# A change to a kernel

A Trainium2 kernel in Tile. Each change is traced through the code before it is run; then its result is given, and at the end why.

## The kernel

This version passes the check below.

~~~python
import math
from contextlib import ExitStack
import concourse.bass as bass
import concourse.tile as tile
from concourse import mybir
from concourse._compat import with_exitstack
from concourse.masks import make_identity
F32 = mybir.dt.float32
F32R = mybir.dt.float32r
AF = mybir.ActivationFunctionType
ALU = mybir.AluOpType
AX = mybir.AxisListType
P = 128
HD = 16
HP = 32
KS = 4 * HD
HG = 4
EPS_LN = 1e-5
EPS = 1e-6
Q_B = 128.0
ROPE_BASE = 10000.0
TWO_PI_HI = 6.28125
TWO_PI_LO = 2.0 * math.pi - 6.28125
ROUND = 1.5 * 2.0**23
SIN_MAX = 3.1415925
@with_exitstack
def xattn_ffn(
    ctx: ExitStack,
    tc: tile.TileContext,
    x: bass.AP,
    ctxT: bass.AP,
    pos: bass.AP,
    wq: bass.AP,
    wkv: bass.AP,
    wout: bass.AP,
    bout: bass.AP,
    wfcT: bass.AP,
    wprojT: bass.AP,
    out: bass.AP,
):
    nc = tc.nc
    B, S, D = x.shape
    C = ctxT.shape[1]
    F = wfcT.shape[1]
    NT = S // P
    NTT = B * NT
    KD, KC, KF = D // P, C // P, F // P
    NH = D // HD
    NG = NH // HG
    NS = 4
    NU = NT * HG // 2
    LEAD = 12
    NES = 4
    VS = HD + 1
    FB = F // 512
    PSUM = bass.MemoryType.PSUM
    const = ctx.enter_context(tc.tile_pool(name="const", bufs=1))
    big = ctx.enter_context(tc.tile_pool(name="big", bufs=1))
    small = ctx.enter_context(tc.tile_pool(name="small", bufs=4))
    dram = ctx.enter_context(tc.tile_pool(name="dram", bufs=1, space=bass.MemoryType.DRAM))
    x_sb = big.tile([P, NTT, D], F32, name="x_sb")
    wq_sb = big.tile([P, KD, D], F32, name="wq_sb", tag="w0")
    wkv_sb = big.tile([P, KC, 2 * D], F32, name="wkv_sb", tag="w1")
    wout_sb = big.tile([P, KD, D], F32, name="wout_sb")
    bout_sb = const.tile([P, D], F32, name="bout_sb")
    wfc_d = dram.tile([D, F], F32, name="wfc_d")
    wproj_d = dram.tile([F, D], F32, name="wproj_d")
    q_st = big.tile([P, NS, 2, S], F32R, name="q_st", tag="w2")
    k_st = big.tile([P, NS, 2, S], F32R, name="k_st", tag="w3")
    q_d = [dram.tile([4 * D, S], F32, name=f"q_d{b}") for b in range(B)]
    k_d = [dram.tile([4 * D, S], F32, name=f"k_d{b}") for b in range(B)]
    av_d = [dram.tile([NG * P, S], F32, name=f"av_d{b}") for b in range(B)]
    rden_d = [dram.tile([NH, S], F32, name=f"rden_d{b}") for b in range(B)]
    trig_d = [dram.tile([P, 2, S], F32, name=f"trig_d{b}") for b in range(B)]
    attn = ExitStack()
    apool = attn.enter_context(tc.tile_pool(name="apool", bufs=2))
    ps_s = attn.enter_context(tc.tile_pool(name="ps_s", bufs=3, space=PSUM))
    ps_v = attn.enter_context(tc.tile_pool(name="ps_v", bufs=1, space=PSUM))
    ps_t = attn.enter_context(tc.tile_pool(name="ps_t", bufs=1, space=PSUM))
    ordered = {
        mybir.EngineType.PE,
        mybir.EngineType.DVE,
        mybir.EngineType.Activation,
        mybir.EngineType.SP,
    }
    order = tc.manual_schedule(engines=ordered)
    order.__enter__()
    def load_x(b, t0=0, n=NT):
        nc.sync.dma_start(
            x_sb[:, b * NT + t0 : b * NT + t0 + n, :],
            x[b, t0 * P : (t0 + n) * P, :].rearrange("(t p) d -> p t d", p=P),
        )
    ctx_tiles = {}
    def load_ctx(b):
        ctx_tiles[b] = apool.tile([P, KC, S], F32, name=f"c_sb{b}", tag="c_sb", bufs=1)
        nc.sync.dma_start(ctx_tiles[b], ctxT[b].rearrange("(k p) s -> p k s", p=P))
    def load_columns(dst, w, c0, c1):
        nc.sync.dma_start(dst[:, :, c0:c1], w[:, c0:c1].rearrange("(k p) n -> p k n", p=P))
    def load_pos(b):
        p = apool.tile([P, S], F32, name=f"pos{b}", tag="wch", bufs=3)
        nc.sync.dma_start(
            p, pos[:, b * S : (b + 1) * S].unsqueeze(0).to_broadcast([P // 2, 2, S])
        )
        return p
    posb = [load_pos(0)]
    load_x(0, 0, 2)
    load_x(0, 2, 2)
    load_columns(wq_sb, wq, 0, P)
    load_ctx(0)
    load_columns(wkv_sb, wkv, 0, P)
    load_columns(wq_sb, wq, P, D)
    load_columns(wkv_sb, wkv, P, 2 * D)
    nc.sync.dma_start(bout_sb, bout.to_broadcast([P, D]))
    ident = const.tile([P, P], F32, name="ident")
    make_identity(nc, ident)
    ones = const.tile([P, P], F32, name="ones")
    nc.gpsimd.memset(ones, 1.0)
    mhalf = const.tile([P, NT], F32, name="mhalf")
    nc.gpsimd.memset(mhalf, -0.5)
    col = const.tile([P, 2], F32, name="col")
    for n in range(2):
        row = apool.tile([P, P], F32, name=f"row{n}", tag="avs")
        if n == 0:
            r3 = row.rearrange("p (h i a) -> p h i a", i=4, a=2)
            for i in range(4):
                nc.gpsimd.memset(r3[:, :, i, :], ROPE_BASE ** (-i / 4.0))
        else:
            r3 = row.rearrange("p (h j r) -> p h j r", j=2, r=HD // 2)
            for j in range(2):
                nc.gpsimd.memset(r3[:, :, j, :], 2.0 * j - 1.0)
        nc.vector.tensor_tensor(row, row, ident, ALU.mult)
        nc.vector.tensor_reduce(col[:, n : n + 1], row, AX.X, ALU.add)
    mparts = []
    for i in range(2):
        mp = apool.tile([P, NT, P], F32, name=f"mparts{i}", tag=f"mparts{i}", bufs=1)
        nc.gpsimd.memset(mp, 0.0)
        mparts.append(mp)
    sel_col = const.tile([P, 2], F32, name="sel_col")
    nc.vector.tensor_reduce(
        sel_col,
        ident.rearrange("p (h c) -> p h c", h=2)[:, :, 0:4].rearrange(
            "p h (l r) -> p r h l", r=2
        ),
        AX.XY,
        ALU.add,
    )
    sel = const.tile([P, 2, P], F32R, name="sel")
    for r in range(2):
        nc.vector.tensor_scalar(sel[:, r, :], ones, sel_col[:, r : r + 1], None, ALU.mult)
    VW = NH * VS + HD
    va = []
    for i in range(2):
        va_i = apool.tile([P, NT, VW], F32, name=f"va{i}", tag=f"va{i}", bufs=1)
        nc.gpsimd.memset(va_i, 1.0)
        va.append(va_i)
    def rstd(var, scale, eps, n, name):
        r = small.tile([P, n], F32, name=name, tag=f"rstd{n}")
        nc.gpsimd.tensor_scalar(r, var, scale, eps, ALU.mult, ALU.add)
        nc.gpsimd.tensor_tensor(r, r, mhalf[:, :n], ALU.pow)
        return r
    trig = big.tile([P, 2, 2, S], F32, name="trig", tag="w5")
    def trig_table(b, pb, e):
        ang = apool.tile([P, 2, S], F32, name=f"ang{b}", tag="es", bufs=NES)
        e.tensor_scalar(ang[:, 0, :], pb, col[:, 0:1], math.pi / 2, ALU.mult, ALU.add)
        e.tensor_scalar(ang[:, 1, :], pb, col[:, 0:1], col[:, 1:2], ALU.mult, ALU.mult)
        for n in range(2):
            a = ang[:, n, :]
            turns = apool.tile([P, S], F32, name=f"turns{b}_{n}", tag="avs")
            e.tensor_scalar(turns, a, 0.5 / math.pi, ROUND, ALU.mult, ALU.add)
            e.tensor_scalar(turns, turns, ROUND, None, ALU.subtract)
            for part in (TWO_PI_HI, TWO_PI_LO):
                if e is nc.vector:
                    e.scalar_tensor_tensor(a, turns, -part, a, ALU.mult, ALU.add)
                else:
                    turn = apool.tile([P, S], F32, name=f"turn{b}_{n}_{part}", tag="low", bufs=1)
                    e.tensor_scalar(turn, turns, part, None, ALU.mult)
                    e.tensor_tensor(a, a, turn, ALU.subtract)
            e.tensor_scalar(a, a, SIN_MAX, -SIN_MAX, ALU.min, ALU.max)
        return ang
    def trig_sin(b, ang):
        if b == 0:
            nc.scalar.activation(trig[:, 0, :, :], ang, AF.Sin)
        else:
            nc.scalar.activation(ang, ang, AF.Sin)
            nc.sync.dma_start(trig_d[b], ang)
    def load_trig(b):
        nc.sync.dma_start(trig[:, b % 2, :, :], trig_d[b])
    prologue = [True]
    later = {}
    def put_off(s, f):
        later.setdefault(s, []).append(f)
    def bank(name):
        if prologue[0]:
            return ps_s.tile([P, 2, S], F32, name=name, tag="s")[:, 0, :]
        return ps_t.tile([P, S], F32, name=name, tag="t")
    norms = {}
    def norm1(b, t):
        if t == 0:
            norms[b] = [small.tile([P, NT, 2], F32, name=f"mv1_{b}", tag="mv1")]
        mv = norms[b][0]
        st = small.tile([P, 6], F32, name=f"st1_{b}_{t}", tag="st1")
        nc.vector.bn_stats(st, x_sb[:, b * NT + t, :])
        nc.vector.bn_aggr(mv[:, t, :], st)
        if t == NT - 1:
            norms[b].append(rstd(mv[:, :, 1], 1.0, EPS_LN, NT, f"r1_{b}"))
    xh, xT = {}, {}
    def normed(b, t):
        tt = b * NT + t
        mv, r = norms[b]
        xh[b, t] = apool.tile([P, D], F32, name=f"xh{tt}", tag="xh")
        nc.vector.tensor_scalar(
            xh[b, t], x_sb[:, tt, :], mv[:, t, 0:1], r[:, t : t + 1], ALU.subtract, ALU.mult
        )
        nc.gpsimd.tensor_tensor(x_sb[:, tt, :], x_sb[:, tt, :], bout_sb, ALU.add)
    def tokens(b, t, s):
        if t == 0:
            xT[b] = big.tile([P, KD, S], F32, name=f"xT{b}", tag="w4")
        tp = bank(f"xtp{b}_{t}")
        for k in range(KD):
            nc.tensor.transpose(
                tp[:, k * P : (k + 1) * P], xh[b, t][:, k * P : (k + 1) * P], ident
            )
        put_off(
            s + 1,
            lambda: nc.scalar.copy(
                xT[b][:, :, t * P : (t + 1) * P], tp.rearrange("p (k n) -> p k n", k=KD)
            ),
        )
    SWAP = [(p // HD) * HD + (p + HD // 2) % HD for p in range(32)]
    def heads(b, n, what, s):
        name = f"{what}{b}_{n}"
        p = bank(f"{what}p{b}_{n}")
        src, w, kk = (xT[b], wq_sb, KD) if what == "q" else (ctx_tiles[b], wkv_sb, KC)
        for k in range(kk):
            nc.tensor.matmul(
                p, w[:, k, n * P : (n + 1) * P], src[:, k, :], start=k == 0, stop=k == kk - 1
            )
        e = nc.vector if prologue[0] else nc.gpsimd
        rot = apool.tile([P, S], F32, name=f"rot_{name}", tag="rot")
        oth = apool.tile([P, S], F32, name=f"oth_{name}", tag="oth")
        high = apool.tile([P, S], F32R, name=f"sh_{name}", tag="sh")
        low = apool.tile([P, S], F32, name=f"sl_{name}", tag="sl")
        dst = (q_d if what == "q" else k_d)[b][n * 4 * P : (n + 1) * 4 * P, :]
        rows = dst.rearrange("(p k) s -> k p s", k=4)
        def turn():
            nc.scalar.copy(rot, p)
            nc.vector.stream_shuffle(oth, p, SWAP)
            e.tensor_tensor(oth, oth, trig[:, b % 2, 1, :], ALU.mult)
            e.tensor_tensor(rot, rot, trig[:, b % 2, 0, :], ALU.mult)
            e.tensor_tensor(rot, rot, oth, ALU.add)
        def split():
            nc.scalar.copy(high, rot)
            e.tensor_tensor(low, rot, high.bitcast(F32), ALU.subtract)
        def store(part, blocks):
            for i in blocks:
                nc.sync.dma_start(rows[i], part)
        hs, ls = ((0, 2), (1, 3)) if what == "q" else ((0, 1), (2, 3))
        put_off(s + 1, turn)
        put_off(s + 4, split)
        put_off(s + 5, lambda: store(high.bitcast(F32), hs))
        put_off(s + 6, lambda: store(low, ls))
    def values(b, t, s):
        p = bank(f"vp{b}_{t}")
        for k in range(KC):
            nc.tensor.matmul(
                p,
                ctx_tiles[b][:, k, t * P : (t + 1) * P],
                wkv_sb[:, k, D : 2 * D],
                start=k == 0,
                stop=k == KC - 1,
            )
        put_off(
            s + 1,
            lambda: nc.scalar.copy(
                va[b % 2][:, t, 0 : NH * VS].rearrange("p (h d) -> p h d", d=VS)[:, :, 0:HD],
                p.rearrange("p (h d) -> p h d", d=HD),
            ),
        )
    def load_stacks(i):
        b, g = divmod(i, NG)
        r0 = g * HG * KS
        for st, d in ((k_st, k_d), (q_st, q_d)):
            nc.sync.dma_start(
                st[:, i % NS, :, :].bitcast(F32),
                d[b][r0 : r0 + HG * KS, :].rearrange("(r p) s -> p r s", p=P),
            )
    half_rows = [slice(h * KS, (h + 1) * KS) for h in range(2)]
    mx = {}
    mrows = {}
    def logits(i, u):
        t, r = divmod(u, 2)
        lp = ps_s.tile([P, 2, S], F32, name=f"lp{i}_{u}", tag="s")
        for h, rows in enumerate(half_rows):
            nc.tensor.matmul(
                lp[:, h, :],
                q_st[rows, i % NS, r, t * P : (t + 1) * P],
                k_st[rows, i % NS, r, :],
                start=True,
                stop=True,
            )
        return lp
    def maxima(i, u, lp):
        t, r = divmod(u, 2)
        if u == 0:
            mx[i] = small.tile([P, NT, 2, 2], F32, name=f"mx{i}", tag="mx")
        nc.vector.tensor_reduce(mx[i][:, t, :, r], lp, AX.X, ALU.max, negate=True)
        if u == NU - 1:
            mp = mparts[i % 2].rearrange("p t (h c) -> p t h c", h=2)
            high = mp[:, :, :, 0:2]
            nc.vector.tensor_copy(high.bitcast(F32R), mx[i])
            nc.vector.tensor_tensor(
                mp[:, :, :, 2:4].bitcast(F32R), mx[i], high, ALU.subtract
            )
    def place_maxima(i, s):
        tp = bank(f"mtp{i}")
        for t in range(NT):
            nc.tensor.transpose(tp[:, t * P : (t + 1) * P], mparts[i % 2][:, t, :], ident)
        def post():
            mrows[i] = apool.tile([P, S], F32R, name=f"mrows{i}", tag="mrows")
            nc.scalar.copy(mrows[i], tp)
        put_off(s + 1, post)
    def exponentials(i, u):
        c, r = divmod(u, 2)
        sp = ps_s.tile([P, 2, S], F32, name=f"sp{i}_{u}", tag="s")
        for h, rows in enumerate(half_rows):
            nc.tensor.matmul(
                sp[:, h, :],
                k_st[rows, i % NS, r, c * P : (c + 1) * P],
                q_st[rows, i % NS, r, :],
                start=True,
                stop=False,
            )
        for h, rows in enumerate(half_rows):
            nc.tensor.matmul(
                sp[:, h, :], sel[rows, r, :], mrows[i][rows, :], start=False, stop=True
            )
        es = apool.tile([P, 2, S], F32, name=f"es{i}_{u}", tag="es", bufs=NES)
        nc.scalar.activation(es, sp, AF.Exp, scale=1.0 / math.sqrt(HD))
        return es
    def weigh(i, c, es, av):
        b, g = divmod(i, NG)
        for r in range(2):
            for h in range(2):
                j = 2 * r + h
                v0 = (g * HG + j) * VS
                nc.tensor.matmul(
                    av[j * HP : (j + 1) * HP, :],
                    va[b % 2][:, c, v0 : v0 + HP],
                    es[r][:, h, :],
                    start=c == 0,
                    stop=c == NT - 1,
                )
    aT = {}
    def attended(i, av, s):
        b, g = divmod(i, NG)
        n = g // 2
        avs = apool.tile([P, S], F32, name=f"avs{i}", tag="avs")
        nc.scalar.copy(avs, av)
        nc.sync.dma_start(av_d[b][g * P : (g + 1) * P, :], avs)
        if g == 0:
            aT[b] = big.tile([P, KD, S], F32, name=f"aT{b}", tag="aT", bufs=2)
        if g % 2 == 0:
            return
        rows = av_d[b][n * 2 * P : (n + 1) * 2 * P, :].rearrange("(h r) s -> h r s", r=HP)
        W = 2 * HG * S // P
        den = small.tile([P, W], F32, name=f"den{i}", tag="den", bufs=2)
        rec = rden_d[b][n * 2 * HG : (n + 1) * 2 * HG, :]
        def fetch():
            nc.sync.dma_start(den, rows[:, HD, :].rearrange("h (q w) -> h q w", w=W))
            nc.sync.dma_start(aT[b][:, n, :], rows[:, 0:HD, :])
        def invert():
            nc.vector.reciprocal(den, den)
            nc.sync.dma_start(rec.rearrange("h (q w) -> (h q) w", w=W), den)
        def spread():
            rb = big.tile([P, S], F32, name=f"rb{i}", tag="rb")
            nc.sync.dma_start(rb, rec.unsqueeze(1).to_broadcast([2 * HG, HD, S]))
            nc.gpsimd.tensor_tensor(aT[b][:, n, :], aT[b][:, n, :], rb, ALU.mult)
        put_off(s + 2, fetch)
        put_off(s + 5, invert)
        put_off(s + 7, spread)
    def projected(b, t, p):
        for k in range(KD):
            nc.tensor.matmul(
                p,
                aT[b][:, k, t * P : (t + 1) * P],
                wout_sb[:, k, :],
                start=k == 0,
                stop=k == KD - 1,
            )
        tt = b * NT + t
        return lambda: nc.vector.tensor_tensor(x_sb[:, tt, :], p, x_sb[:, tt, :], ALU.add)
    NW = F // P
    wsums = const.tile([P, 2 * NW], F32, name="wsums")
    gam_fc = const.tile([P, 3], F32, name="gam_fc")
    gam_pr = const.tile([P, 3], F32, name="gam_pr")
    def chunk(c):
        if c < NW:
            k, n = divmod(c, FB)
            rows, cols = slice(k * P, (k + 1) * P), slice(n * 512, (n + 1) * 512)
            return wfcT[rows, cols], wfc_d[rows, cols], gam_fc
        rows = slice((c - NW) * P, (c - NW + 1) * P)
        return wprojT[rows, :], wproj_d[rows, :], gam_pr
    def sum_chunk(c, s):
        w = apool.tile([P, D], F32, name=f"wm{c}", tag="wch", bufs=3)
        nc.sync.dma_start(w, chunk(c)[0])
        put_off(
            s + 6,
            lambda: nc.vector.tensor_reduce(
                wsums[:, c : c + 1], w, AX.X, ALU.add, apply_absolute_value=True
            ),
        )
    def sign_chunk(c, s):
        w = apool.tile([P, D], F32, name=f"ws{c}", tag="wch", bufs=3)
        src, dst, gam = chunk(c)
        nc.sync.dma_start(w, src)
        low = apool.tile([P, D], F32, name=f"low{c}", tag="low", bufs=1)
        nc.gpsimd.tensor_scalar(low, w, gam[:, 2:3], None, ALU.is_lt)
        nc.gpsimd.tensor_scalar(w, w, gam[:, 1:2], None, ALU.is_gt)
        nc.gpsimd.tensor_tensor(w, w, low, ALU.subtract)
        put_off(s + 6, lambda: nc.sync.dma_start(dst, w))
    def mean_abs(layer, gam, s):
        total = small.tile([P, 1], F32, name=f"total{layer}", tag="total")
        nc.vector.tensor_reduce(
            total, wsums[:, layer * NW : (layer + 1) * NW], AX.X, ALU.add
        )
        gp = bank(f"gp{layer}")
        nc.tensor.matmul(gp[:, 0:1], ones, total, start=True, stop=True)
        def post():
            nc.vector.tensor_scalar(gam[:, 0:1], gp[:, 0:1], 1.0 / (F * D), None, ALU.mult)
            nc.vector.tensor_scalar(gam[:, 1:2], gam[:, 0:1], EPS, 0.5, ALU.add, ALU.mult)
            nc.vector.tensor_scalar(gam[:, 2:3], gam[:, 1:2], -1.0, None, ALU.mult)
        put_off(s + 1, post)
    n_groups = B * NG
    def run(s):
        for f in later.pop(s, []):
            f()
    for t in range(NT):
        norm1(0, t)
    for b in range(1, B):
        posb.append(load_pos(b))
    trig_sin(0, trig_table(0, posb[0], nc.vector))
    normed(0, 0)
    normed(0, 1)
    s0 = -1000
    steps = [
        lambda s: heads(0, 0, "k", s),
        lambda s: tokens(0, 0, s),
        lambda s: tokens(0, 1, s),
        lambda s: tokens(0, 2, s),
        lambda s: tokens(0, 3, s),
        None,
        lambda s: heads(0, 0, "q", s),
        lambda s: values(0, 0, s),
        lambda s: values(0, 1, s),
        lambda s: heads(0, 1, "k", s),
        lambda s: values(0, 2, s),
        lambda s: values(0, 3, s),
        lambda s: heads(0, 1, "q", s),
    ]
    for n, step in enumerate(steps):
        run(s0)
        if step:
            step(s0)
        if n in (1, 2):
            normed(0, n + 1)
        s0 += 1
    angs = [trig_table(b, posb[b], nc.vector if b < 3 else nc.gpsimd) for b in range(1, B)]
    for n in range(4):
        run(s0)
        s0 += 1
    load_stacks(0)
    load_x(1)
    for n in range(4):
        run(s0)
        s0 += 1
    assert not later
    for i in range(1, 4):
        load_stacks(i)
    nc.sync.dma_start(wout_sb, wout.rearrange("(k p) n -> p k n", p=P))
    lps = {}
    for n in range(LEAD + 2):
        if n < LEAD:
            lps[n] = logits(*divmod(n, NU))
        if n > 0 and n - 1 < LEAD:
            maxima(*divmod(n - 1, NU), lps.pop(n - 1))
        if n == NU + 1:
            place_maxima(0, 0)
            run(1)
    for b in range(1, B):
        trig_sin(b, angs[b - 1])
    prologue[0] = False
    av, es = {}, {}
    for s in range(n_groups * NU + 3):
        i, u = divmod(s, NU)
        b, g = divmod(i, NG)
        on = i < n_groups
        run(s)
        if u == 2 and i > 0:
            attended(i - 1, av.pop(i - 1), s)
        if on:
            if u == 3 and 4 <= i + 3 < n_groups:
                load_stacks(i + 3)
            es[u] = exponentials(i, u)
        ahead = divmod(s + LEAD, NU)
        if ahead[0] < n_groups:
            lp = logits(*ahead)
            maxima(*ahead, lp)
        if on and b + 1 < B:
            if g == 2 and u < NT:
                norm1(b + 1, u)
            if g == 3 and u in (0, 2, 3, 5):
                normed(b + 1, (0, None, 1, 2, None, 3)[u])
        if u % 2:
            j, c = (i, (u - 3) // 2) if u > 1 else (i - 1, NT - 1)
            if 0 <= j < n_groups:
                if c == 0:
                    av[j] = ps_v.tile([P, S], F32, name=f"av{j}", tag="v")
                weigh(j, c, (es[2 * c], es[2 * c + 1]), av[j])
        if not on:
            continue
        if i == 0 and u == 0:
            load_x(2)
        if i == 1 and u == 0:
            load_x(3)
        if g == 3 and u == 0 and b + 1 < B:
            load_trig(b + 1)
            load_ctx(b + 1)
        if u in (2, 6):
            c = 2 * i + u // 4
            if c < 2 * NW:
                sum_chunk(c, s)
            c -= 18
            if 0 <= c < 2 * NW:
                sign_chunk(c, s)
        if u == 5 and i + 1 < n_groups:
            place_maxima(i + 1, s)
        elif u == 6 and i == 8:
            mean_abs(0, gam_fc, s)
        elif u == 6 and i == 16:
            mean_abs(1, gam_pr, s)
        elif g in (0, 2) and u in (0, 2):
            heads(b, 2 + g // 2, "kq"[u // 2], s)
        elif g in (4, 6) and u in (0, 2) and b + 1 < B:
            heads(b + 1, (g - 4) // 2, "kq"[u // 2], s)
        elif g == 3 and u in (1, 3, 4, 6) and b + 1 < B:
            tokens(b + 1, (None, 0, None, 1, 2, None, 3)[u], s)
        elif g in (5, 7) and u in (1, 3) and b + 1 < B:
            values(b + 1, g - 5 + u // 2, s)
        elif b > 0 and (g, u) in ((1, 6), (1, 7), (3, 7), (5, 7)):
            t = ((1, 6), (1, 7), (3, 7), (5, 7)).index((g, u))
            put_off(s + 1, projected(b - 1, t, bank(f"op{b - 1}_{t}")))
        if b == B - 1 and g == 4 and u == 0:
            wfc_sb = []
            for k, tag in enumerate(("w0", "w1", "w4", "w5")):
                wfc_sb.append(big.tile([P, F], F32R, name=f"wfc{k}", tag=tag))
                nc.sync.dma_start(wfc_sb[k].bitcast(F32), wfc_d[k * P : (k + 1) * P, :])
    wproj_sb = []
    for i in range(2):
        w = big.tile([P, KF // 2, D], F32R, name=f"wproj{i}", tag=f"w{2 + i}")
        r0 = i * (F // 2)
        nc.sync.dma_start(
            w.bitcast(F32), wproj_d[r0 : r0 + F // 2, :].rearrange("(k p) n -> p k n", p=P)
        )
        wproj_sb.append(w)
    for s in sorted(later):
        run(s)
    order.__exit__(None, None, None)
    attn.close()
    fpool = ctx.enter_context(tc.tile_pool(name="fpool", bufs=2))
    ps_x = ctx.enter_context(tc.tile_pool(name="ps_x", bufs=2, space=PSUM))
    ps_h = ctx.enter_context(tc.tile_pool(name="ps_h", bufs=4, space=PSUM))
    ps_o = ctx.enter_context(tc.tile_pool(name="ps_o", bufs=2, space=PSUM))
    def center(dst, src, mean):
        nc.vector.tensor_scalar(dst, src, mean, None, ALU.subtract)
    def greatest(x, name):
        size = small.tile([P, 3], F32, name=f"size_{name}", tag="size")
        nc.vector.tensor_reduce(size[:, 0:1], x, AX.X, ALU.max, apply_absolute_value=True)
        for i, sign in ((1, 1.0), (2, -1.0)):
            nc.vector.tensor_scalar(
                size[:, i : i + 1], size[:, 0:1], sign * (Q_B - EPS) / Q_B, None, ALU.mult
            )
        return size
    def clip(x, size):
        nc.vector.tensor_scalar(x, x, size[:, 1:2], size[:, 2:3], ALU.min, ALU.max)
    def factor(var, scale, eps, gam, name):
        r = rstd(var, scale, eps, 1, f"r_{name}")
        f = small.tile([P, 1], F32, name=f"f_{name}", tag=f"f_{name[0]}")
        nc.gpsimd.tensor_tensor(f, r, gam[:, 0:1], ALU.mult)
        return f
    def high_part(tp, name, tag):
        high = fpool.tile([P, 4, P], F32R, name=f"{tag}h_{name}", tag=f"{tag}h")
        nc.scalar.copy(high, tp)
        return high
    def low_part(tp, high, name, tag):
        low = fpool.tile([P, 4, P], F32R, name=f"{tag}l_{name}", tag=f"{tag}l")
        nc.vector.tensor_tensor(low, tp, high.bitcast(F32), ALU.subtract)
        return low
    def transposed(src, name):
        tp = ps_x.tile([P, 4, P], F32, name=f"tp_{name}", tag="x")
        for k in range(4):
            nc.tensor.transpose(tp[:, k, :], src[:, k * P : (k + 1) * P], ident)
        return tp
    mv1, f1, dtp, dT = {}, {}, {}, {}
    h, st3, mv2, f2, size2, ftp, fT, op = {}, {}, {}, {}, {}, {}, {}, {}
    def stats(i):
        st = small.tile([P, 6], F32, name=f"st2_{i}", tag="st2")
        mv1[i] = small.tile([P, 2], F32, name=f"mv2_{i}", tag="mv2")
        nc.vector.bn_stats(st, x_sb[:, i, :])
        nc.vector.bn_aggr(mv1[i], st)
        f1[i] = factor(mv1[i][:, 1:2], 1.0 + EPS, EPS * EPS_LN, gam_fc, f"a{i}")
    def prepare(i):
        d = fpool.tile([P, D], F32, name=f"d{i}", tag="d")
        center(d, x_sb[:, i, :], mv1[i][:, 0:1])
        clip(d, greatest(d, f"a{i}"))
        return d
    def first_T(i, d):
        tp = transposed(d, f"d{i}")
        high = high_part(tp, f"{i}", "dT")
        dT[i] = (high, low_part(tp, high, f"{i}", "dT"))
    def first(i, n):
        if n == 0:
            h[i] = fpool.tile([P, F], F32, name=f"h{i}", tag="h", bufs=3)
            st3[i] = small.tile([P, FB, 6], F32, name=f"st3_{i}", tag="st3")
        cols = slice(n * 512, (n + 1) * 512)
        hp = ps_h.tile([P, 512], F32, name=f"hp{i}_{n}", tag="h")
        for half in range(2):
            for k in range(KD):
                nc.tensor.matmul(
                    hp,
                    dT[i][half][:, k, :],
                    wfc_sb[k][:, cols],
                    start=half == 0 and k == 0,
                    stop=half == 1 and k == KD - 1,
                )
        nc.scalar.activation(h[i][:, cols], hp, AF.Gelu, scale=f1[i])
    def first_stats(i, n):
        nc.vector.bn_stats(st3[i][:, n, :], h[i][:, n * 512 : (n + 1) * 512])
        if n == FB - 1:
            mv2[i] = small.tile([P, 2], F32, name=f"mv3_{i}", tag="mv3")
            nc.vector.bn_aggr(mv2[i], st3[i].rearrange("p n s -> p (n s)"))
            f2[i] = factor(mv2[i][:, 1:2], 1.0, EPS, gam_pr, f"b{i}")
    def second_T(i, n):
        ftp[i, n] = transposed(h[i][:, n * 512 : (n + 1) * 512], f"f{i}_{n}")
        fT[i, n] = high_part(ftp[i, n], f"{i}_{n}", "fT")
    def second_low(i, n):
        fT[i, n] = (fT[i, n], low_part(ftp[i, n], fT[i, n], f"{i}_{n}", "fT"))
    def second(i, n):
        if n == 0:
            op[i] = ps_o.tile([P, D], F32, name=f"fp{i}", tag="o")
        for half in range(2):
            for k in range(4):
                kk = 4 * n + k
                nc.tensor.matmul(
                    op[i],
                    fT[i, n][half][:, k, :],
                    wproj_sb[kk // (KF // 2)][:, kk % (KF // 2), :],
                    start=half == 0 and kk == 0,
                    stop=half == 1 and kk == KF - 1,
                )
    def finish(i):
        b, t = divmod(i, NT)
        o = fpool.tile([P, D], F32, name=f"o{i}", tag="o")
        nc.vector.scalar_tensor_tensor(o, op[i], f2[i], x_sb[:, i, :], ALU.mult, ALU.add)
        nc.sync.dma_start(out[b, t * P : (t + 1) * P, :], o)
    ordered = {mybir.EngineType.PE, mybir.EngineType.DVE, mybir.EngineType.Activation}
    with tc.manual_schedule(engines=ordered):
        stats(0)
        stats(1)
        first_T(0, prepare(0))
        for i in range(NTT + 2):
            a, m, z = i < NTT, 1 <= i <= NTT, i >= 2
            if z:
                second_T(i - 2, 0)
            if m:
                first_stats(i - 1, FB - 1)
            if z:
                second_low(i - 2, 0)
            if a:
                first(i, 0)
            if z:
                second_T(i - 2, 1)
            if m:
                center(h[i - 1], h[i - 1], mv2[i - 1][:, 0:1])
            if a:
                first_stats(i, 0)
            if z:
                second_low(i - 2, 1)
                second(i - 2, 0)
            if a:
                first(i, 1)
            if m:
                size2[i - 1] = greatest(h[i - 1], f"b{i - 1}")
            if z:
                second_T(i - 2, 2)
            if a:
                first_stats(i, 1)
            if z:
                second_low(i - 2, 2)
            if m:
                clip(h[i - 1], size2[i - 1])
            if z:
                second(i - 2, 1)
            if a:
                first(i, 2)
            if i + 1 < NTT:
                d = prepare(i + 1)
            if z:
                second_T(i - 2, 3)
            if a:
                first_stats(i, 2)
            if z:
                second_low(i - 2, 3)
                second(i - 2, 2)
            if i + 1 < NTT:
                first_T(i + 1, d)
            if i + 2 < NTT:
                stats(i + 2)
            if a:
                first(i, 3)
            if i == 1:
                for t in range(NT):
                    p = ps_o.tile([P, D], F32, name=f"op{B - 1}_{t}", tag="o")
                    projected(B - 1, t, p)()
            if z:
                second(i - 2, 3)
                finish(i - 2)
def kernel(
    x,
    ctx_1024,
    fside_BxSx2_0,
    L0_xattn_Wq,
    L0_xattn_Wkv,
    L0_xattn_Wout,
    L0_xattn_bout,
    L0_ffn_w_fc,
    L0_ffn_w_proj,
):
    import numpy as np
    import concourse.bacc as bacc
    from concourse.bass_utils import run_bass_kernel_spmd
    D = np.shape(x)[-1]
    def by_pair(w):
        w = np.asarray(w)
        w = w.reshape(w.shape[0], D // HD, 2, 4, 2).transpose(0, 1, 4, 3, 2)
        return w.reshape(w.shape[0], D)
    wkv = np.asarray(L0_xattn_Wkv)
    arrays = {
        "x": np.asarray(x),
        "ctxT": np.asarray(ctx_1024).transpose(0, 2, 1),
        "pos": np.asarray(fside_BxSx2_0).reshape(-1, 2).T,
        "wq": by_pair(L0_xattn_Wq),
        "wkv": np.concatenate([by_pair(wkv[:, :D]), wkv[:, D:]], axis=1),
        "wout": np.asarray(L0_xattn_Wout),
        "bout": np.asarray(L0_xattn_bout).reshape(1, D),
        "wfcT": np.asarray(L0_ffn_w_fc).T,
        "wprojT": np.asarray(L0_ffn_w_proj).T,
    }
    arrays = {f"in_{k}": np.ascontiguousarray(a) for k, a in arrays.items()}
    nc = bacc.Bacc("TRN2", target_bir_lowering=False, num_devices=1)
    args = [
        nc.dram_tensor(k, a.shape, mybir.dt.from_np(a.dtype), kind="ExternalInput").ap()
        for k, a in arrays.items()
    ]
    args.append(nc.dram_tensor("out", np.shape(x), F32, kind="ExternalOutput").ap())
    with tile.TileContext(nc) as tc:
        xattn_ffn(tc, *args)
    r = run_bass_kernel_spmd(nc, [arrays], core_ids=[0])
    return r.results[0]["out"]
~~~

## The check

Each version is built for the chip and then run in the instruction-level simulator with its race detector on. The run must end, and the outputs must be finite and agree with the reference within bounds. A version can fail by a data race, a semaphore race, a deadlock, NaN or inf, wrong values, a read of memory that it has not written, or a refusal by the build. The simulator fills memory that was never written with NaN and refuses most reads of bytes that still belong to an earlier tile. Tile gives a tile its slot at its first write; tiles of one tag take their slots in the order in which the code first writes them, while other ready work may be reordered; a deadlock over slots is found when the kernel is built.

## Change 1, to the kernel above

~~~diff
--- before.py
+++ after.py
@@ -53,6 +53,7 @@
     NES = 4
     VS = HD + 1
     FB = F // 512
+    UB = 5
     PSUM = bass.MemoryType.PSUM
     const = ctx.enter_context(tc.tile_pool(name="const", bufs=1))
     big = ctx.enter_context(tc.tile_pool(name="big", bufs=1))
@@ -65,8 +66,7 @@
     bout_sb = const.tile([P, D], F32, name="bout_sb")
     wfc_d = dram.tile([D, F], F32, name="wfc_d")
     wproj_d = dram.tile([F, D], F32, name="wproj_d")
-    q_st = big.tile([P, NS, 2, S], F32R, name="q_st", tag="w2")
-    k_st = big.tile([P, NS, 2, S], F32R, name="k_st", tag="w3")
+    q_st, k_st = {}, {}
     q_d = [dram.tile([4 * D, S], F32, name=f"q_d{b}") for b in range(B)]
     k_d = [dram.tile([4 * D, S], F32, name=f"k_d{b}") for b in range(B)]
     av_d = [dram.tile([NG * P, S], F32, name=f"av_d{b}") for b in range(B)]
@@ -150,7 +150,7 @@
     VW = NH * VS + HD
     va = []
     for i in range(2):
-        va_i = apool.tile([P, NT, VW], F32, name=f"va{i}", tag=f"va{i}", bufs=1)
+        va_i = big.tile([P, NT, VW], F32, name=f"va{i}", tag=f"va{i}")
         nc.gpsimd.memset(va_i, 1.0)
         va.append(va_i)
     def rstd(var, scale, eps, n, name):
@@ -279,9 +279,10 @@
     def load_stacks(i):
         b, g = divmod(i, NG)
         r0 = g * HG * KS
-        for st, d in ((k_st, k_d), (q_st, q_d)):
+        for n, st, d in (("k", k_st, k_d), ("q", q_st, q_d)):
+            st[i] = big.tile([P, 2, S], F32R, name=f"{n}_st{i}", tag=f"{n}_st{i % NS}")
             nc.sync.dma_start(
-                st[:, i % NS, :, :].bitcast(F32),
+                st[i].bitcast(F32),
                 d[b][r0 : r0 + HG * KS, :].rearrange("(r p) s -> p r s", p=P),
             )
     half_rows = [slice(h * KS, (h + 1) * KS) for h in range(2)]
@@ -293,8 +294,8 @@
         for h, rows in enumerate(half_rows):
             nc.tensor.matmul(
                 lp[:, h, :],
-                q_st[rows, i % NS, r, t * P : (t + 1) * P],
-                k_st[rows, i % NS, r, :],
+                q_st[i][rows, r, t * P : (t + 1) * P],
+                k_st[i][rows, r, :],
                 start=True,
                 stop=True,
             )
@@ -325,8 +326,8 @@
         for h, rows in enumerate(half_rows):
             nc.tensor.matmul(
                 sp[:, h, :],
-                k_st[rows, i % NS, r, c * P : (c + 1) * P],
-                q_st[rows, i % NS, r, :],
+                k_st[i][rows, r, c * P : (c + 1) * P],
+                q_st[i][rows, r, :],
                 start=True,
                 stop=False,
             )
@@ -430,6 +431,43 @@
             nc.vector.tensor_scalar(gam[:, 1:2], gam[:, 0:1], EPS, 0.5, ALU.add, ALU.mult)
             nc.vector.tensor_scalar(gam[:, 2:3], gam[:, 1:2], -1.0, None, ALU.mult)
         put_off(s + 1, post)
+    wproj_sb = {}
+    def load_second(i):
+        for n in "kq":
+            f = len(wproj_sb)
+            w = big.tile([P, 2, D], F32R, name=f"wproj{f}", tag=f"{n}_st{i % NS}")
+            nc.sync.dma_start(
+                w.bitcast(F32),
+                wproj_d[f * P : (f + 2) * P, :].rearrange("(k p) n -> p k n", p=P),
+            )
+            for k in range(2):
+                wproj_sb[f + k] = w[:, k, :]
+    mv1, f1, dT = {}, {}, {}
+    def stats(i):
+        st = small.tile([P, 6], F32, name=f"st2_{i}", tag="st2")
+        mv1[i] = small.tile([P, 2], F32, name=f"mv2_{i}", tag="mv2")
+        nc.vector.bn_stats(st, x_sb[:, i, :])
+        nc.vector.bn_aggr(mv1[i], st)
+        f1[i] = rstd(mv1[i][:, 1:2], 1.0 + EPS, EPS * EPS_LN, 1, f"r_a{i}")
+    def prepare(i, pool, tag):
+        d = pool.tile([P, D], F32, name=f"d{i}", tag=tag)
+        nc.vector.tensor_scalar(
+            d, x_sb[:, i, :], mv1[i][:, 0:1], f1[i], ALU.subtract, ALU.mult
+        )
+        return d
+    def first_T(i, d, bank):
+        b, t = divmod(i, NT)
+        if t == 0:
+            dT[b] = (
+                big.tile([P, KD, S], F32R, name=f"dTh{b}", tag="aT", bufs=2),
+                big.tile([P, KD, S], F32R, name=f"dTl{b}", tag=f"va{b % 2}"),
+            )
+        tp = bank(f"tp_d{i}")
+        for k in range(KD):
+            nc.tensor.transpose(tp[:, k, :], d[:, k * P : (k + 1) * P], ident)
+        high, low = (x[:, :, t * P : (t + 1) * P] for x in dT[b])
+        nc.scalar.copy(high, tp)
+        nc.vector.tensor_tensor(low, tp, high.bitcast(F32), ALU.subtract)
     n_groups = B * NG
     def run(s):
         for f in later.pop(s, []):
@@ -549,181 +587,193 @@
         elif b > 0 and (g, u) in ((1, 6), (1, 7), (3, 7), (5, 7)):
             t = ((1, 6), (1, 7), (3, 7), (5, 7)).index((g, u))
             put_off(s + 1, projected(b - 1, t, bank(f"op{b - 1}_{t}")))
+        if b == B - 1 and g >= NG - NS and u == NU - 1:
+            load_second(i)
         if b == B - 1 and g == 4 and u == 0:
             wfc_sb = []
             for k, tag in enumerate(("w0", "w1", "w4", "w5")):
                 wfc_sb.append(big.tile([P, F], F32R, name=f"wfc{k}", tag=tag))
                 nc.sync.dma_start(wfc_sb[k].bitcast(F32), wfc_d[k * P : (k + 1) * P, :])
-    wproj_sb = []
-    for i in range(2):
-        w = big.tile([P, KF // 2, D], F32R, name=f"wproj{i}", tag=f"w{2 + i}")
-        r0 = i * (F // 2)
-        nc.sync.dma_start(
-            w.bitcast(F32), wproj_d[r0 : r0 + F // 2, :].rearrange("(k p) n -> p k n", p=P)
-        )
-        wproj_sb.append(w)
     for s in sorted(later):
         run(s)
+    for t in range(NT):
+        stats(t)
+    for t in range(NT):
+        first_T(t, prepare(t, apool, "xh"), lambda name: ps_t.tile([P, KD, P], F32, name=name, tag="t"))
     order.__exit__(None, None, None)
     attn.close()
     fpool = ctx.enter_context(tc.tile_pool(name="fpool", bufs=2))
-    ps_x = ctx.enter_context(tc.tile_pool(name="ps_x", bufs=2, space=PSUM))
-    ps_h = ctx.enter_context(tc.tile_pool(name="ps_h", bufs=4, space=PSUM))
-    ps_o = ctx.enter_context(tc.tile_pool(name="ps_o", bufs=2, space=PSUM))
-    def center(dst, src, mean):
-        nc.vector.tensor_scalar(dst, src, mean, None, ALU.subtract)
-    def greatest(x, name):
-        size = small.tile([P, 3], F32, name=f"size_{name}", tag="size")
-        nc.vector.tensor_reduce(size[:, 0:1], x, AX.X, ALU.max, apply_absolute_value=True)
-        for i, sign in ((1, 1.0), (2, -1.0)):
-            nc.vector.tensor_scalar(
-                size[:, i : i + 1], size[:, 0:1], sign * (Q_B - EPS) / Q_B, None, ALU.mult
-            )
-        return size
-    def clip(x, size):
-        nc.vector.tensor_scalar(x, x, size[:, 1:2], size[:, 2:3], ALU.min, ALU.max)
-    def factor(var, scale, eps, gam, name):
-        r = rstd(var, scale, eps, 1, f"r_{name}")
-        f = small.tile([P, 1], F32, name=f"f_{name}", tag=f"f_{name[0]}")
-        nc.gpsimd.tensor_tensor(f, r, gam[:, 0:1], ALU.mult)
-        return f
-    def high_part(tp, name, tag):
-        high = fpool.tile([P, 4, P], F32R, name=f"{tag}h_{name}", tag=f"{tag}h")
-        nc.scalar.copy(high, tp)
-        return high
-    def low_part(tp, high, name, tag):
-        low = fpool.tile([P, 4, P], F32R, name=f"{tag}l_{name}", tag=f"{tag}l")
-        nc.vector.tensor_tensor(low, tp, high.bitcast(F32), ALU.subtract)
-        return low
-    def transposed(src, name):
-        tp = ps_x.tile([P, 4, P], F32, name=f"tp_{name}", tag="x")
-        for k in range(4):
-            nc.tensor.transpose(tp[:, k, :], src[:, k * P : (k + 1) * P], ident)
-        return tp
-    mv1, f1, dtp, dT = {}, {}, {}, {}
-    h, st3, mv2, f2, size2, ftp, fT, op = {}, {}, {}, {}, {}, {}, {}, {}
-    def stats(i):
-        st = small.tile([P, 6], F32, name=f"st2_{i}", tag="st2")
-        mv1[i] = small.tile([P, 2], F32, name=f"mv2_{i}", tag="mv2")
-        nc.vector.bn_stats(st, x_sb[:, i, :])
-        nc.vector.bn_aggr(mv1[i], st)
-        f1[i] = factor(mv1[i][:, 1:2], 1.0 + EPS, EPS * EPS_LN, gam_fc, f"a{i}")
-    def prepare(i):
-        d = fpool.tile([P, D], F32, name=f"d{i}", tag="d")
-        center(d, x_sb[:, i, :], mv1[i][:, 0:1])
-        clip(d, greatest(d, f"a{i}"))
-        return d
-    def first_T(i, d):
-        tp = transposed(d, f"d{i}")
-        high = high_part(tp, f"{i}", "dT")
-        dT[i] = (high, low_part(tp, high, f"{i}", "dT"))
-    def first(i, n):
-        if n == 0:
-            h[i] = fpool.tile([P, F], F32, name=f"h{i}", tag="h", bufs=3)
-            st3[i] = small.tile([P, FB, 6], F32, name=f"st3_{i}", tag="st3")
-        cols = slice(n * 512, (n + 1) * 512)
-        hp = ps_h.tile([P, 512], F32, name=f"hp{i}_{n}", tag="h")
-        for half in range(2):
-            for k in range(KD):
+    ps_h = ctx.enter_context(tc.tile_pool(name="ps_h", bufs=2, space=PSUM))
+    ps_o = ctx.enter_context(tc.tile_pool(name="ps_o", bufs=1, space=PSUM))
+    ps_x = ctx.enter_context(tc.tile_pool(name="ps_x", bufs=1, space=PSUM))
+    ps_m = ctx.enter_context(tc.tile_pool(name="ps_m", bufs=1, space=PSUM))
+    mean_w = fpool.tile([P, P], F32, name="mean_w", bufs=1)
+    nc.gpsimd.memset(mean_w, 1.0 / P)
+    ones_r = fpool.tile([P, P], F32R, name="ones_r", bufs=1)
+    wsum = fpool.tile([P, D], F32, name="wsum", bufs=1)
+    hid, rel, parts, shift, acc, fin, outs, opre = {}, {}, {}, {}, {}, {}, {}, {}
+    def xbank(name):
+        return ps_x.tile([P, KD, P], F32, name=name, tag="x")
+    def first(b, f):
+        hp = ps_h.tile([P, S], F32, name=f"hp{b}_{f}", tag="h")
+        for k in range(KD):
+            for half in range(2):
                 nc.tensor.matmul(
                     hp,
-                    dT[i][half][:, k, :],
-                    wfc_sb[k][:, cols],
+                    wfc_sb[k][:, f * P : (f + 1) * P],
+                    dT[b][half][:, k, :],
                     start=half == 0 and k == 0,
                     stop=half == 1 and k == KD - 1,
                 )
-        nc.scalar.activation(h[i][:, cols], hp, AF.Gelu, scale=f1[i])
-    def first_stats(i, n):
-        nc.vector.bn_stats(st3[i][:, n, :], h[i][:, n * 512 : (n + 1) * 512])
-        if n == FB - 1:
-            mv2[i] = small.tile([P, 2], F32, name=f"mv3_{i}", tag="mv3")
-            nc.vector.bn_aggr(mv2[i], st3[i].rearrange("p n s -> p (n s)"))
-            f2[i] = factor(mv2[i][:, 1:2], 1.0, EPS, gam_pr, f"b{i}")
-    def second_T(i, n):
-        ftp[i, n] = transposed(h[i][:, n * 512 : (n + 1) * 512], f"f{i}_{n}")
-        fT[i, n] = high_part(ftp[i, n], f"{i}_{n}", "fT")
-    def second_low(i, n):
-        fT[i, n] = (fT[i, n], low_part(ftp[i, n], fT[i, n], f"{i}_{n}", "fT"))
-    def second(i, n):
-        if n == 0:
-            op[i] = ps_o.tile([P, D], F32, name=f"fp{i}", tag="o")
+        hid[b, f] = fpool.tile([P, S], F32, name=f"h{b}_{f}", tag="h", bufs=3)
+        nc.scalar.activation(hid[b, f], hp, AF.Gelu, scale=gam_fc[:, 0:1])
+    def shifted(b):
+        p = ps_m.tile([P, S], F32, name=f"sp{b}", tag="m")
+        nc.tensor.matmul(p, mean_w, hid[b, 0], start=True, stop=True)
+        shift[b] = fpool.tile([P, S], F32, name=f"shift{b}", tag="shift", bufs=1)
+        nc.scalar.copy(shift[b], p)
+    def relative(b, f):
+        u = fpool.tile([P, S], F32, name=f"u{b}_{f}", tag="u", bufs=3)
+        nc.vector.tensor_tensor(u, hid.pop((b, f)), shift[b], ALU.subtract)
+        high = fpool.tile([P, S], F32R, name=f"uh{b}_{f}", tag="uh", bufs=UB)
+        nc.scalar.copy(high, u)
+        sq = fpool.tile([P, S], F32, name=f"sq{b}_{f}", tag="sq")
+        nc.scalar.activation(sq, u, AF.Square)
+        if f == 0:
+            acc[b] = [
+                fpool.tile([P, S], F32, name=f"acc{n}{b}", tag=f"acc{n}") for n in range(2)
+            ]
+            nc.gpsimd.memset(acc[b][0], 0.0)
+            nc.gpsimd.memset(acc[b][1], 0.0)
+        nc.gpsimd.tensor_tensor(acc[b][1], acc[b][1], sq, ALU.add)
+        rel[b, f] = (u, high)
+    def low_part(b, f):
+        u, high = rel.pop((b, f))
+        low = fpool.tile([P, S], F32R, name=f"ul{b}_{f}", tag="ul", bufs=UB)
+        nc.vector.tensor_tensor(low, u, high.bitcast(F32), ALU.subtract)
+        nc.vector.tensor_tensor(acc[b][0], acc[b][0], u, ALU.add)
+        parts[b, f] = (high, low)
+    def second(b, f, t):
+        if f == 0 and t == 0:
+            outs[b] = [
+                ps_o.tile([P, D], F32, name=f"fp{b}_{i}", tag=f"o{i}") for i in range(NT)
+            ]
         for half in range(2):
-            for k in range(4):
-                kk = 4 * n + k
+            nc.tensor.matmul(
+                outs[b][t],
+                parts[b, f][half][:, t * P : (t + 1) * P],
+                wproj_sb[f],
+                start=half == 0 and f == 0,
+                stop=half == 1 and f == KF - 1,
+            )
+    def column_sums():
+        p = ps_m.tile([P, D], F32, name="wsp", tag="m")
+        for f in range(KF):
+            nc.tensor.matmul(p, ones_r, wproj_sb[f], start=f == 0, stop=f == KF - 1)
+        nc.scalar.copy(wsum, p)
+    def totals(b):
+        p = ps_m.tile([P, 2, NT], F32, name=f"tot{b}", tag="m")
+        for n in range(2):
+            for t in range(NT):
                 nc.tensor.matmul(
-                    op[i],
-                    fT[i, n][half][:, k, :],
-                    wproj_sb[kk // (KF // 2)][:, kk % (KF // 2), :],
-                    start=half == 0 and kk == 0,
-                    stop=half == 1 and kk == KF - 1,
+                    p[:, n, t : t + 1],
+                    acc[b][n][:, t * P : (t + 1) * P],
+                    ones[:, 0:1],
+                    start=True,
+                    stop=True,
                 )
-    def finish(i):
-        b, t = divmod(i, NT)
-        o = fpool.tile([P, D], F32, name=f"o{i}", tag="o")
-        nc.vector.scalar_tensor_tensor(o, op[i], f2[i], x_sb[:, i, :], ALU.mult, ALU.add)
+        m = small.tile([P, 3, NT], F32, name=f"m{b}", tag="m")
+        nc.vector.tensor_scalar(m[:, 0, :], p[:, 0, :], -1.0 / F, None, ALU.mult)
+        nc.vector.tensor_scalar(m[:, 1, :], p[:, 1, :], 1.0 / F, None, ALU.mult)
+        nc.gpsimd.tensor_tensor(m[:, 2, :], m[:, 0, :], m[:, 0, :], ALU.mult)
+        nc.gpsimd.tensor_tensor(m[:, 1, :], m[:, 1, :], m[:, 2, :], ALU.subtract)
+        r = rstd(m[:, 1, :], 1.0, EPS, NT, f"r_b{b}")
+        nc.gpsimd.tensor_tensor(r, r, gam4, ALU.mult)
+        fin[b] = (m, r)
+    def centered(b, t):
+        o = fpool.tile([P, D], F32, name=f"o{b}_{t}", tag="o", bufs=4)
+        nc.vector.scalar_tensor_tensor(
+            o, wsum, fin[b][0][:, 0, t : t + 1], outs[b][t], ALU.mult, ALU.add
+        )
+        opre[b, t] = o
+    def finish(b, t):
+        o = opre.pop((b, t))
+        nc.vector.scalar_tensor_tensor(
+            o, o, fin[b][1][:, t : t + 1], x_sb[:, b * NT + t, :], ALU.mult, ALU.add
+        )
         nc.sync.dma_start(out[b, t * P : (t + 1) * P, :], o)
     ordered = {mybir.EngineType.PE, mybir.EngineType.DVE, mybir.EngineType.Activation}
     with tc.manual_schedule(engines=ordered):
-        stats(0)
-        stats(1)
-        first_T(0, prepare(0))
-        for i in range(NTT + 2):
-            a, m, z = i < NTT, 1 <= i <= NTT, i >= 2
-            if z:
-                second_T(i - 2, 0)
-            if m:
-                first_stats(i - 1, FB - 1)
-            if z:
-                second_low(i - 2, 0)
-            if a:
-                first(i, 0)
-            if z:
-                second_T(i - 2, 1)
-            if m:
-                center(h[i - 1], h[i - 1], mv2[i - 1][:, 0:1])
-            if a:
-                first_stats(i, 0)
-            if z:
-                second_low(i - 2, 1)
-                second(i - 2, 0)
-            if a:
-                first(i, 1)
-            if m:
-                size2[i - 1] = greatest(h[i - 1], f"b{i - 1}")
-            if z:
-                second_T(i - 2, 2)
-            if a:
-                first_stats(i, 1)
-            if z:
-                second_low(i - 2, 2)
-            if m:
-                clip(h[i - 1], size2[i - 1])
-            if z:
-                second(i - 2, 1)
-            if a:
-                first(i, 2)
-            if i + 1 < NTT:
-                d = prepare(i + 1)
-            if z:
-                second_T(i - 2, 3)
-            if a:
-                first_stats(i, 2)
-            if z:
-                second_low(i - 2, 3)
-                second(i - 2, 2)
-            if i + 1 < NTT:
-                first_T(i + 1, d)
-            if i + 2 < NTT:
-                stats(i + 2)
-            if a:
-                first(i, 3)
-            if i == 1:
+        nc.vector.tensor_copy(ones_r, ones)
+        gam4 = small.tile([P, NT], F32, name="gam4", tag="gam4")
+        nc.gpsimd.tensor_scalar(gam4, ones[:, 0:NT], gam_pr[:, 0:1], None, ALU.mult)
+        steps = [(b, f) for b in range(B) for f in range(KF)]
+        todo = list(steps)
+        after = {}
+        ds = {}
+        hold = 0
+        def behind(n, f):
+            after.setdefault(n, []).append(f)
+        for n in range(len(steps) + 4):
+            on = n < len(steps)
+            if on:
+                b, f = steps[n]
+                first(b, f)
+                if f == 1:
+                    shifted(b)
+                    relative(b, 0)
+                if f > 0:
+                    relative(b, f)
+                if f == 1:
+                    low_part(b, 0)
+                if f > 0:
+                    low_part(b, f)
+                if f == KF - 1 and on:
+                    behind(n + 1, lambda b=b: totals(b))
+            if on and b == 0 and f < NT:
+                projected(B - 1, f, xbank(f"op{B - 1}_{f}").rearrange("p k n -> p (k n)"))()
+            if on and b + 1 < B and 2 <= f < 2 + 3 * NT:
+                t, m = divmod(f - 2, 3)
+                i = (b + 1) * NT + t
+                if m == 0:
+                    stats(i)
+                elif m == 1:
+                    ds[i] = prepare(i, fpool, "d")
+            if on and b + 1 < B and f >= 5 and f % 3 == 2:
+                i = (b + 1) * NT + f // 3 - 1
+                first_T(i, ds.pop(i), xbank)
+            if n == 7:
+                column_sums()
+            count = 0
+            while todo and count < 2 and n >= hold:
+                sb, sf = todo[0]
+                m = sb * KF + sf
+                if on and n - m < (3 if sf == 0 else 2):
+                    break
+                if sb == B - 1 and sf >= KF - 2:
+                    break
+                todo.pop(0)
+                count += 1
                 for t in range(NT):
-                    p = ps_o.tile([P, D], F32, name=f"op{B - 1}_{t}", tag="o")
-                    projected(B - 1, t, p)()
-            if z:
-                second(i - 2, 3)
-                finish(i - 2)
+                    second(sb, sf, t)
+                if sf == KF - 1:
+                    hold = n + 3
+                    for t in range(NT):
+                        behind(n, lambda b=sb, t=t: centered(b, t))
+                        behind(n + 1 + t, lambda b=sb, t=t: finish(b, t))
+                    break
+            for x in after.pop(n, []):
+                x()
+            if not on and len(todo) == 2:
+                break
+        for n in sorted(after):
+            for x in after[n]:
+                x()
+        for t in range(NT):
+            for sb, sf in todo:
+                second(sb, sf, t)
+            centered(B - 1, t)
+            finish(B - 1, t)
 def kernel(
     x,
     ctx_1024,
~~~

### Trace

1. Hunks, roughly in diff order.
 - `UB = 5` is a new constant.
 - `q_st`/`k_st` become dicts. `load_stacks` makes one [P,2,S] tile per group under tags `k_st{i%4}`/`q_st{i%4}`, and the operands in `logits` and `exponentials` are renamed.
 - `va0`/`va1` move from `apool` to `big`.
 - `load_second` puts `wproj` tiles under the stack tags.
 - New `stats`, `prepare` and `first_T` use tags `xh`, `aT`, `va{b%2}` and `t`.
 - The FFN is rewritten with hidden features on partitions. Its PSUM pools are `ps_h` 2, `ps_o` tags o0..o3, `ps_x` 1 and `ps_m` 1. Clipping is dropped, and the mean and variance come from sums.

2. Sizes. The calls `load_x(3)`, `first(i, 3)` and the 512-wide chunks give B=4, S=D=512, NT=KD=4, F=2048, KF=16, NH=32, NG=8, NU=8 and 32 groups. KC is not printed. The passing version's own fit allows at most 2, as step 4 shows.

3. PSUM space. 2+4+1+1 = 8 banks, each tile at most 2 KiB. All eight are used and none is left over.

4. SBUF space, in bytes per partition with KC=2.
 - `big`: x 32768; w0, w1, wout, w4, w5 5×8192; stacks 8×4096; aT 16384; rb 2048; va 2×8960. Total 142848.
 - `const` is 4384. `small` is about 1792, less than before because `size`, `st3`, `mv3` and the `f_` tags went.
 - `apool` without va is 61440, so phase one totals 210464, about 512 under the passing version.
 - `fpool`: mean_w 512, ones_r 512, wsum 2048, h 6144, shift 2048, u 6144, uh 10240, sq 4096, acc 8192, ul 10240, o 8192, d 4096. Total 62464.
 - Phase two is 211488. The Trainium skill's SBUF page gives about 208 KiB (212992) usable, so roughly 1.5 KB remains. It fits, though narrowly. KC=3 would have put the passing version above the limit.

5. Stacks. Does `load_stacks(i + 3)` at u=3 overwrite a live stack? Tag (i+3)%4 last held group i-1, whose final reader is `exponentials(i-1, 7)`, traced earlier. Logits of group i+3 start at s+12, that is at group i+1, u=4, after the load.

6. `load_second(i)` runs at i=28..31, u=7. In the same trip `es[u] = exponentials(i, u)` comes earlier and is the last reader of both stacks. SP waits on that PE work, which needs no later SP DMA, so no cycle forms. Each call adds four entries through `f = len(wproj_sb)`: 0,2 then 4,6 up to 12,14, so keys 0..15 all exist. The source rows `wproj_d` are signed at chunks 16..31 (i=17..24) and stored six steps later, before i=28.

7. `aT` slots. `dTh0` is the fifth tile of a two-slot tag. `aT[2]` was last read by `projected(2, t)` during b=3, so its slot is free, while `aT[3]` stays live for `projected(B - 1, f, ...)` at n=0..3. `dTh1` is first written at n=5, after those. `dTh2` is written at n=21, after `first(0, 15)` at n=15; `dTh3` at n=37, after n=31. No slot wait turns back on itself.

8. `va` slots. `dTl0` takes `va0`, whose last readers are batch 2's `weigh`; `dTl1` takes `va1`, last read by batch 3, and is written in phase two. 8192 bytes fit in 8960.

9. Early `stats`/`first_T` read x_sb tiles 0..3. Their projection was finished during b=1. Four `mv2` and four `rstd1` tiles match bufs=4. With one `ps_t` slot, the PE transpose of t+1 waits for the ACT copy and DVE subtraction of t. DVE's order is prepare, subtract, prepare, so it closes.

10. Phase-two preparation. Stats of tile 4 run at f=2, prepare at f=3, `first_T` at f=5; the rest follow at f=8, 11 and 14. At f=14, i=4+14//3-1=7, and `ds[7]` was written at f=12. All four token blocks of `dT[1]` exist before n=16. For i=12..15, projection at n=0..3 precedes stats at n≥34.

11. `uh`/`ul` with five slots.
 - At n=3, tiles 0..3 are live, then `second` takes 0 and 1. After that the lag is two.
 - At n=17, `second(0,15)` sets `hold = 20`. Steps 16 and 17 become live at n=17, 18 at n=18, 19 at n=19 and 20 at n=20: exactly five.
 - After writing the fifth, n=20 releases 16 and 17; n=21 takes 18 and 19; n=22 takes 20.
 The sixth tile never precedes a release in program order.

12. Engine order at n=1. ACT: gelu 1, shift copy, high 0, square 0, high 1, square 1. DVE: u0, u1, low0, add, low1, add. PE's shift matmul needs gelu 0. Every wait points back. `shift` bufs=1: batch 1 writes it at n=17 after its last reader at n=15. `sq` is freed by GpSimd adds, and those read only SBUF.

13. `ps_m` order: shift n=1, column sums n=7, totals n=16, shift n=17; each is evacuated before the next. Does `start=True` on eight columns of one bank hurt? The PSUM page of the Trainium skill says it clears bits, not data, and none of these groups is reopened.

14. Output banks. `centered(0, t)` is queued for n=17 and popped that same trip, after `second(0,15)`. Batch 1's first `second` is at n=20. `fin[0]` is filled at n=16 and `wsum` at n=7. Four `o` tiles are finished at n=18..21, and the next four begin at n=33.

15. Last batch. At n=63 `second(3,13)` runs, leaving 14 and 15. At n=64 `totals(3)` is popped and the loop breaks with `len(todo) == 2`. The tail issues 14 and 15 per t, with stop at f=15, then centers and finishes.

16. Arithmetic. The output is Σu·w − mean(u)·Σw, scaled by rstd·gamma, with u=h−shift. This equals the centred product; variance is also shift-invariant. The dropped clip factor 1−7.8e-9 is below fp32 resolution. `d` now carries rstd while gelu's scale carries `gam_fc`, the same product.

17. Names and operands. `gam4` is bound before the first `totals` call; reusing `x` as a loop variable follows the last `load_x`. F32R operands are produced by ACT or DVE writes into F32R tiles, or by the bitcast DMA. GpSimd touches no PSUM.

18. Forecast: no fault found. The riskiest new access is the five-slot `uh`/`ul` ring across a batch change, closed by `hold = n + 3` with `count < 2`. The tight SBUF total is the remaining doubt.

Verdict before the run: it passes the check (chance of passing: 84 in 100).

### Result

The version passed the check.

## Why change 1 passed

A near version deadlocked:

~~~text
DeadlockException: Deadlock detected!
Tile acc03_7474 (needed by I-7476, InstMemset from kernel.py::646) is waiting for a slot of tag 'acc0' of pool 'fpool' (bufs=2); all of that tag's slots are held by acc01_6322, acc02_6898.
Tile acc13_7475 (needed by I-7477, InstMemset from kernel.py::647) is waiting for a slot of tag 'acc1' of pool 'fpool' (bufs=2); all of that tag's slots are held by acc11_6323, acc12_6899.
Tile o0_3_6354 (needed by I-6355, InstTensorScalarPtr from kernel.py::695) is waiting for a slot of tag 'o' of pool 'fpool' (bufs=3); all of that tag's slots are held by o0_0_6348, o0_1_6350, o0_2_6352.
[cut]
~~~

From that version to this one:

~~~diff
--- before.py
+++ after.py
@@ -692,5 +692,5 @@
         fin[b] = (m, r)
     def centered(b, t):
-        o = fpool.tile([P, D], F32, name=f"o{b}_{t}", tag="o", bufs=3)
+        o = fpool.tile([P, D], F32, name=f"o{b}_{t}", tag="o", bufs=4)
         nc.vector.scalar_tensor_tensor(
             o, wsum, fin[b][0][:, 0, t : t + 1], outs[b][t], ALU.mult, ALU.add
~~~

The tightest new spot is the `o` ring. When the last `second` of a batch is issued (n=17 for batch 0), `behind(n, lambda b=sb, t=t: centered(b, t))` queues four calls, so DVE writes four `o` tiles in a row. The first release needs `finish(b, 0)`, queued by `behind(n + 1 + t, ...)` for n=18. DVE is in `ordered`, so it keeps code order, and the fourth write cannot wait for a `finish` behind it. The new line `tag="o", bufs=4` gives each of the four its own slot. Batch 0 finishes at n=18..21 and batch 1 starts writing at n=33. The last batch alternates `centered` and `finish`.

The near version had `bufs=3`. Its message shows `o0_3_6354` waiting on `o0_0`, `o0_1` and `o0_2`, which matches this. The `acc03` and `acc13` memsets, on GpSimd outside `ordered`, likely only ran ahead and piled up behind the stalled DVE. The rule is that slots free only after their readers and that a manually scheduled engine keeps code order. It comes from the code and the message. The build found the cycle, so nothing reached a chip.

The trace in hindsight. The forecast was right. Step 14 decided it: it placed the four `centered` calls at n=17, their finishes at n=18..21 and the next four at n=33, all of which recount. It did not set those four tiles against `bufs=4`, and step 18 named the `uh`/`ul` ring as the riskiest access instead. That ring also recounts to exactly five live tiles at n=20.

The totals 210464 and 211488 recount. Steps 2 and 4 rest on inferred shapes, KC=2 among them, because the inputs are not printed. The pass settles the space doubt for the build.

To carry over. When a manually ordered engine writes several tiles of one tag before that same engine's first reader of any of them, and that engine is a reader of each of them, count the burst against the tag's `bufs`: one slot short is a deadlock, not a delay.
